# A change to a kernel

A Trainium2 kernel in raw Bass. Each change is traced through the code before it is run; then its result is given, and at the end why.

## The inputs

From the reference program:

~~~python
kernel_name = 'mk_xattn_ffn_d2_seqx_r8_e70cd4'
~~~

The reference program's inputs, by name, type and shape:

~~~text
x: float32 [8, 128, 128]
ctx_1024: float32 [8, 128, 128]
mask_BxSxS2_ik1: int32 [8, 128, 128]
mask_1x1xSxS2_ik1: int32 [1, 1, 128, 128]
L0_xattn_Wq: float32 [128, 128]
L0_xattn_Wk: float32 [128, 128]
L0_xattn_Wv: float32 [128, 128]
L0_xattn_Wo: float32 [128, 128]
L0_ffn_w_gate: float32 [512, 128]
L0_ffn_w_up: float32 [512, 128]
L0_ffn_w_down: float32 [128, 512]
L1_xattn_Wq: float32 [8, 8]
L1_xattn_Wk: float32 [8, 8]
L1_xattn_Wv: float32 [8, 8]
L1_xattn_Wo: float32 [128, 128]
L1_xattn_bo: float32 [128]
L1_ffn_W1: float32 [8, 256, 128]
L1_ffn_b1: float32 [8, 256]
L1_ffn_W2: float32 [8, 128, 256]
L1_ffn_b2: float32 [8, 128]
L1_ffn_Wg: float32 [8, 128]
L1_ffn_bg: float32 [8]
~~~

## The kernel

This version passes the check below. Parts that the changes do not touch are left out, as marked.

~~~python
from contextlib import ExitStack
import concourse.bass as bass
from concourse import mybir
F32 = mybir.dt.float32
BF16 = mybir.dt.bfloat16
I32 = mybir.dt.int32
ALU = mybir.AluOpType
ACT = mybir.ActivationFunctionType
AX = mybir.AxisListType
P = 128
NB = 8
H, DH = 16, 8
UNITS = 2 * NB
GROUPS = H // 2
PARTS = 6
HALF = 64
HROWS = PARTS * DH
ROWS = HALF + HROWS
MROWS = ROWS + 6
INNER = 512
E, HID = 8, 256
ZCH = E * HID // P
MASKED = -(2.0 ** 100)
KSLOTS = 5
EPS = 1e-5
ROUND = 12582912.0
QMAX = 127.0
ATTN_SCALE = (DH ** -0.5, P ** -0.5)
C_ID, C_IOTA, C_FROM1, C_FROM2 = 0, P, P + E, P + 1 + E
C_N = P + 2 + E
BANK = {"max": "A", "gate": "A", "up": "A", "y": "A", "exp": "B", "z": "B", "xT": "P", "q": "P", "fxT": "P",
        "mxT": "P", "kv": "X", "hT": "X", "down": "X", "logit": "X", "wm": "X", "qb": "Q", "qs": "Q",
        "pv": "O", "oT": "O", "aT": "O", "wo": "O"}
RING = {"A": 2, "B": 2, "P": 1, "X": 1, "Q": 1, "O": 1}
READERS = {"max": ("dve.max",), "gate": ("dve.z1",), "up": ("dve.up",), "y": ("dve.y",), "exp": ("act.exp",),
           "z": ("act.z",), "xT": ("act.xT",), "q": ("dve.rq",), "fxT": ("act.fxT",), "mxT": ("act.mxT",),
           "kv": ("dve.rk",), "hT": ("act.hT",), "down": ("dve.dn",), "logit": ("dve.lg",), "wm": ("dve.wm",),
           "qb": ("act.qb",), "qs": ("act.qs",), "pv": ("act.pv",), "oT": ("dve.at",), "aT": ("act.aT",),
           "wo": ("dve.wo",)}
UNIT_ORDER = ((0, 0), (0, 1), (0, 2), (0, 3), (0, 4), (0, 5), (0, 6), (1, 0), (0, 7), (1, 1), (1, 2),
              (1, 3), (1, 4), (1, 5), (1, 6), (1, 7))
ATTENTION = (
    ("dve.st", 1),
    ("dve.ag", 1, "dve.st"),
    ("pool.pw", 1, "dve.ag"),
    ("dve.nm", 1, "pool.pw"),
    ("pe.kv", 1),
    ("act.kh", 1, "pe.kv"),
    ("act.v", 1, "pe.kv"),
# ... lines 50 to 86 left out
STEPS = (
# ... lines 88 to 135 left out
ONCE = (
# ... lines 137 to 145 left out
ONCE_FOR = {(0, "pe.gate"): ("dve.wc",), (0, "pe.up"): ("dve.wc",), (0, "pe.down"): ("dve.wc",),
            (0, "dve.qc"): ("dve.wm",), (1, "pe.max"): ("pool.m1",), (1, "pe.y"): ("dve.bp",)}
TIME = {
# ... lines 149 to 173 left out
SLOTS = {"dve.nm": ((2, "pe.xT"),), "act.kh": ((2, "sp.ks"),), "act.v": ((KSLOTS, "pe.pv"),),
# ... lines 175 to 179 left out
LAYER_SLOTS = (
    {"dve.fn": ((2, "dve.xr"),), "dve.xr": ((2, "dve.xq"),), "dve.xq": ((2, "pe.fxT"),),
     "act.fxT": ((2, "pe.gate"), (2, "pe.up")), "act.th": ((1, "dve.z1"),), "dve.z1": ((1, "dve.up"),),
     "dve.up": ((2, "dve.hr"),), "dve.hr": ((1, "dve.hq"),), "dve.hq": ((2, "pe.hT"),), "act.hT": ((2, "pe.down"),)},
    {"dve.fn": ((2, "pe.mxT"),), "act.mxT": ((2, "pe.z"), (2, "pe.logit")), "act.z": ((2, "pe.y"),),
     "dve.y": ((2, "pool.sum"),), "pool.sum": ((2, "sp.out"),)},
)
ARRIVES = {"dve.st": (4.2, 7.2), "pe.kv": (5.0, 7.2), "dve.mk": (10.5, 10.5), "dve.ws": (12.0, 12.5, 13.0),
           "pool.m1": (13.5,), "pool.xb": (15.0,), "dve.bp": (16.0,), "pe.logit": (21.0,), "pe.xT": (5.0,)}
AFTER_LAYER0 = ("dve.st", "pool.xb")
LATENCY = 0.1
SAME = 0.03
PATIENCE = 0.01
START = (-36, -22, 2, -46, 42, 62, 14, 36, 63, 53, 102, 61, 36, 4, 44, -80)
BIAS = (
    {"dve.ws": 21, "pe.wm": 27, "dve.wm": -76, "dve.wa": -25, "dve.wb": -2, "dve.wc": -27, "pool.m1": 72,
     "dve.bp": 103, "dve.mk": 206, "dve.st": -36, "dve.ag": 3, "pool.pw": 163, "dve.nm": -12, "pe.kv": 75,
     "act.kh": 74, "act.v": 103, "dve.rk": 22, "pool.km": -15, "pool.kl": 41, "sp.ks": -36, "pe.xT": 26,
     "act.xT": 88, "pe.q": -127, "act.qh": 105, "dve.rq": -49, "pool.qm": -169, "pool.ql": -174,
     "pe.qs": -10, "act.qs": -193, "pe.max": -27, "dve.max": -24, "dve.m1": -114, "dve.mr": 38,
     "dve.m2": -157, "dve.m3": -14, "pe.qb": -112, "act.qb": 208, "pe.exp": -128, "act.exp": 12,
     "pe.pv": 35, "act.pv": -60, "pe.oT": -227, "dve.rd": 7, "dve.at": -147, "pe.aT": -35, "act.aT": -83,
     "pe.wo": -104, "dve.wo": -135, "dve.fs": 25, "dve.fa": -120, "pool.fp": 20, "dve.fn": -50,
     "dve.q0": -270, "dve.qa": -67, "dve.qi": 207, "dve.qc": -69, "dve.xr": 35, "dve.xq": 309,
     "pe.fxT": -26, "act.fxT": -89, "pe.gate": 18, "act.th": -26, "dve.z1": 55, "pe.up": 38, "dve.up": 152,
     "dve.h0": 42, "dve.h1": -186, "dve.h2": -13, "dve.h3": 44, "dve.hr": -29, "dve.hq": -109,
     "pe.hT": -149, "act.hT": -42, "pe.down": 39, "dve.dn": 23},
    {"pool.xb": -21, "dve.st": 76, "dve.ag": -117, "pool.pw": -44, "dve.nm": -106, "pe.kv": 170,
     "act.kh": 230, "act.v": 195, "dve.rk": -61, "pool.km": 27, "pool.kl": 24, "sp.ks": -208, "pe.xT": -78,
     "act.xT": -61, "pe.q": -67, "act.qh": -166, "dve.rq": -109, "pool.qm": -27, "pool.ql": -166,
     "pe.qs": 170, "act.qs": 84, "pe.max": -179, "dve.max": -60, "dve.m1": -109, "dve.mr": -126,
     "dve.m2": -125, "dve.m3": -236, "pe.qb": -35, "act.qb": -16, "pe.exp": 105, "act.exp": -28,
     "pe.pv": -69, "act.pv": -101, "pe.oT": 25, "dve.rd": 178, "dve.at": 95, "pe.aT": -21, "act.aT": -247,
     "pe.wo": -134, "dve.wo": -4, "dve.fs": -47, "dve.fa": -50, "pool.fp": -208, "dve.fn": -77,
     "pe.mxT": 165, "act.mxT": 73, "pe.logit": 57, "dve.lg": 257, "dve.t8": 34, "dve.td": -6,
     "dve.ti": -252, "dve.tc": 56, "act.e": -24, "dve.c1": 28, "dve.c2": -62, "dve.c3": -66, "dve.c4": -81,
     "dve.c5": -50, "pe.z": 73, "act.z": -89, "pe.y": 208, "dve.y": -160, "pool.sum": 175, "sp.out": 22},
)
def steps_of(n):
    return (ONCE if n == 0 else ()) + STEPS[UNIT_ORDER[n][0]]
def plan():
    number = {unit: n for n, unit in enumerate(UNIT_ORDER)}
    parts = [{s[0]: s[1] for s in ONCE + steps} for steps in STEPS]
    queues = {}
# ... lines 224 to 233 left out
    def ready(name, n, i, before):
        l, b = UNIT_ORDER[n]
        needs = [(s, n, -(-(i + 1) * parts[l][s] // parts[l][name]) - 1) for s in before]
        for ring, reader in SLOTS.get(name, ()):
            if n >= ring:
                needs.append((reader, n - ring, parts[0][reader] - 1))
        for ring, reader in LAYER_SLOTS[l].get(name, ()):
            if b >= ring:
                needs.append((reader, number[l, b - ring], parts[l][reader] - 1))
        if name in AFTER_LAYER0 and l == 1:
            needs.append(("dve.dn", number[0, b], 0))
        if b == 0:
            needs += [(s, 0, parts[0][s] - 1) for s in ONCE_FOR.get((l, name), ())]
        if name == "dve.bp" and i:
            needs.append((name, n, i - 1))
        if name.startswith("pe."):
            bank = BANK[name[3:]]
# ... lines 251 to 274 left out
        first, t, name, engine = best
# ... lines 276 to 283 left out
def build(nc, x, ctxT, mask0, mask0T, mask1, mask1T, w0q, w0kv, w0o, w1q, w1kv, w1o, bo,
# ... lines 285 to 288 left out
    def place(name, n):
        return n if name in in_attention else units[n][1] if name not in {s[0] for s in ONCE} else 0
    fills, before = {}, {}
# ... lines 292 to 296 left out
    with ExitStack() as ctx:
        def sb(name, shape, dt=F32):
            return ctx.enter_context(nc.sbuf_tensor(name, shape, dt))
        def sem(name):
            return ctx.enter_context(nc.semaphore(name))
        banks = {k: [ctx.enter_context(nc.psum_tensor(f"ps_{k}{i}", [P, 512], F32)) for i in range(RING[k])]
                 for k in "ABPQOX"}
        done = {name: sem("done_" + name.replace(".", "_")) for name in counts if not name.startswith("sp.")}
        def psum(name, u, i=0):
            return banks[BANK[name]][before[name, u, i][0]]
        def after(eng, step, u, i=None):
            eng.wait_ge(done[step], u * counts[step] + (counts[step] if i is None else i + 1))
        def ends(ins, step):
            ins.then_inc(done[step], 1)
        def wait_free(eng, name, u, i=0):
            last = before[name, u, i][1]
            if last is not None:
                for reader in READERS[last[0]]:
                    after(eng, reader, last[1], last[2])
        def wait_landed(eng, n):
            eng.wait_ge(ks_landed[n % 2], 16 * (n // 2 + 1))
# ... lines 318 to 320 left out
        m0_i = sb("m0_i", [P, NB, P], I32)
        m0T_i = sb("m0T_i", [P, NB, P], I32)
        m1_i = sb("m1_i", [P, P], I32)
        m1T_i = sb("m1T_i", [P, P], I32)
# ... lines 325 to 328 left out
        wq_sb = [sb(f"wq{l}_sb", [P, P]) for l in range(2)]
        wkv_sb = [sb(f"wkv{l}_sb", [P, 2 * P]) for l in range(2)]
        wo_sb = [sb(f"wo{l}_sb", [P, P]) for l in range(2)]
        bo_sb = sb("bo_sb", [P, P])
        wf_sb = sb("wf_sb", [P, 3, INNER])
# ... lines 334 to 338 left out
        w1_sb = sb("w1_sb", [P, ZCH, P])
        w2_sb = sb("w2_sb", [P, ZCH, P])
        b1_sb = sb("b1_sb", [P, ZCH])
        b2_sb = sb("b2_sb", [P, E * P])
        b2_f = sb("b2_f", [P, E * P])
        b2_h = sb("b2_h", [P, E * P], BF16)
        b2_p = sb("b2_p", [P, E * P], BF16)
        gT_sb = sb("gT_sb", [P, E])
        gb_sb = sb("gb_sb", [P, E])
        cst_sb = sb("cst_sb", [P, C_N])
        id_b = sb("id_b", [P, P], BF16)
        rows3 = sb("rows3", [P, P], BF16)
        ones = sb("ones", [P, P])
        ident = cst_sb[:, C_ID:C_ID + P]
        iota = cst_sb[:, C_IOTA:C_IOTA + E]
        st6 = sb("st6", [P, 4, NB, 6])
        mv = sb("mv", [P, 4, NB, 2])
        hv = sb("hv", [P, 4, NB, 1])
        ry = sb("ry", [P, 4, NB, 1])
        half = sb("half", [P, 1])
        xh = sb("xh", [P, 2, P])
        fh = sb("fh", [P, 2, 2, P])
        xT = sb("xT", [P, 2, P])
        qst = sb("qst", [P, 3, GROUPS, P], BF16)
        kst = sb("kst", [P, 2, 2, GROUPS, P], BF16)
        qr = sb("qr", [P, 2, P])
        kr = sb("kr", [P, 2, P])
# ... lines 366 to 370 left out
        nm = sb("nm", [P, 2, H])
# ... lines 372 to 376 left out
        fs = sb("fs", [P, NB, 16])
        xr = sb("xr", [P, 2, P])
        xq = sb("xq", [P, 2, P], BF16)
        xqT = sb("xqT", [P, 2, P], BF16)
        th = sb("th", [P, INNER])
        z1 = sb("z1", [P, INNER])
        z2 = sb("z2", [P, 2, INNER])
        hr = sb("hr", [P, INNER])
        hq = sb("hq", [P, 2, INNER], BF16)
        hqT = sb("hqT", [P, 2, 4, P], BF16)
        mxT = sb("mxT", [P, 2, P])
        lg = sb("lg", [P, NB, 4, E])
        top_i = sb("top_i", [P, NB, E], mybir.dt.uint32)
        ls = sb("ls", [P, NB, 12])
        comb = sb("comb", [P, NB, E])
        hid = sb("hid", [P, 2, ZCH, P])
        yc = sb("yc", [P, 2, E, P])
        out_sb = sb("out_sb", [P, 2, P])
        s_cst, s_x0, s_x, s_ctx0, s_ctx, s_wq, s_wkv, s_w1, s_wo, s_b2, s_moe = [sem(n + "_in") for n in (
            "cst", "x0", "x", "ctx0", "ctx", "w0q", "w0kv", "w1", "w0o", "b2", "moe")]
        s_mask, s_mask1 = [sem("mask0_in"), sem("mask0T_in")], [sem("mask1_in"), sem("mask1T_in")]
        s_wf = [sem(f"wf_in{k}") for k in range(3)]
        zeros_ready, ones_ready, id_ready = sem("zeros_ready"), sem("ones_ready"), sem("id_ready")
        bank_zero, last_out_ready, last_sum = sem("bank_zero"), sem("last_out_ready"), sem("last_sum")
        ks_landed = [sem("ks_landed0"), sem("ks_landed1")]
        s_out = [sem("out_stored0"), sem("out_stored1")]
        var_ready, small_ready = sem("var_ready"), sem("small_ready")
        sum_ready = sem("sum_ready")
        def q_parts(n, first, parts):
            st = qst[:, n % 3, :, :].rearrange("p g (j c) -> p (g j) c", j=2)
            return st[:, :, first * DH:(first + parts) * DH].rearrange("p h (c r) -> p h c r", c=parts)
        def k_part(n, odd, part):
            base = kst[:, n % 2, :, :, :]
            row = [list(d) for d in base.ap][0]
            at = base.offset + (2 * part + odd) * DH
            return bass.AP(base.tensor, at, [row, [P, GROUPS], [GROUPS * P + HALF, 2], [1, DH]])
        def k_copies(n, odd, j, first=0, parts=3):
            st = kst[:, n % 2, j, :, HALF * j:HALF * j + HROWS].rearrange("p g (c t r) -> p g c t r", c=3, t=2)
            return st[:, :, first:first + parts, odd, :]
        def grp(ap):
            return ap.rearrange("p (h r) -> p h r", h=H)
        def copies(ap, parts):
            return grp(ap).unsqueeze(2).broadcast_to([P, H, parts, DH])
        def by_pair(ap):
            return ap.rearrange("p (g j r) -> p g j r", g=GROUPS, j=2)
        def key_copies(ap, j, parts):
            return by_pair(ap)[:, :, j, :].unsqueeze(2).broadcast_to([P, GROUPS, parts, DH])
        def head_max(n):
            st = qst[:, n % 3, :, ROWS:MROWS].rearrange("p g (j c) -> p g j c", j=2)
            return st, mx[:, n % 2, :].rearrange("p (g j) -> p g j", j=2), nm[:, n % 2, :].rearrange(
                "p (g j) -> p g j", j=2)
        block = ctx.enter_context(nc.Block())
        @block.sync
        def _(sp):
            sp.dma_start(x_sb[:, 0, :], x[0]).then_inc(s_x0, 16)
            sp.dma_start(cst_sb[:, :], cst).then_inc(s_cst, 16)
            sp.dma_start(x_sb[:, 1:NB, :], x[1:NB].rearrange("b t d -> t b d")).then_inc(s_x, 16)
            sp.dma_start(m0_i[:, :, :], mask0.rearrange("b q k -> q b k")).then_inc(s_mask[0], 16)
            sp.dma_start(m0T_i[:, :, :], mask0T).then_inc(s_mask[1], 16)
            sp.dma_start(wo_sb[0][:, :], w0o).then_inc(s_wo, 16)
            for k, src in enumerate((wg, wu, wd)):
                sp.dma_start(wf_sb[:, k, :], src).then_inc(s_wf[k], 16)
            sp.dma_start(m1_i[:, :], mask1).then_inc(s_mask1[0], 16)
            sp.dma_start(m1T_i[:, :], mask1T).then_inc(s_mask1[1], 16)
            for dst, src in ((wq_sb[1], w1q), (wkv_sb[1], w1kv), (wo_sb[1], w1o),
                             (bo_sb, bo.partition_broadcast(P))):
                sp.dma_start(dst[:, :], src).then_inc(s_w1, 16)
            sp.dma_start(b2_sb[0:3, :], mb2.partition_broadcast(3)).then_inc(s_b2, 16)
            sp.dma_start(w1_sb[:, :, :], m1T).then_inc(s_moe, 16)
            sp.dma_start(w2_sb[:, :, :], m2T).then_inc(s_moe, 16)
            sp.dma_start(b1_sb[:, :], mb1).then_inc(s_moe, 16)
            sp.dma_start(gT_sb[:, :], gT).then_inc(s_moe, 16)
            sp.dma_start(gb_sb[:, :], gb.partition_broadcast(P)).then_inc(s_moe, 16)
            for name, n, _ in order["sp"]:
                b = units[n][1]
                if name == "ks":
                    after(sp, "pool.kl", n)
                    if n >= KSLOTS:
                        after(sp, "pe.exp", n - KSLOTS)
                    if n >= 2:
                        wait_landed(sp, n - 2)
                    sp.dma_start_transpose(kblk[:, n % KSLOTS, :, :, :].rearrange("p j g k -> p (j g) k"),
                                           kst[:, n % 2, :, :, :].rearrange("p j g c -> p (j g c)")
                                           ).then_inc(ks_landed[n % 2], 16)
                if name == "out":
                    if b < NB - 1:
                        after(sp, "pool.sum", b)
                    else:
                        sp.wait_ge(last_out_ready, 1)
                    sp.dma_start(out[b], out_sb[:, b % 2, :]).then_inc(s_out[b % 2], 16)
            for stored in s_out:
                sp.wait_ge(stored, 8 * NB)
        @block.gpsimd
        def _(pool):
            zeros = lambda ap: pool.memset(ap.bitcast(F32), 0.0)
            small, sums = [0], [0]
            def power(k, b, step, u):
                pool.tensor_scalar(hv[:, k, b, 0:1], mv[:, k, b, 1:2], EPS, None, ALU.add).then_inc(var_ready, 1)
                small[0] += 1
                pool.wait_ge(var_ready, small[0])
                ends(pool.tensor_tensor(ry[:, k, b, :], hv[:, k, b, 0:1], half[:, :], ALU.pow), step)
            def sum_part(ins):
                ins.then_inc(sum_ready, 1)
                sums[0] += 1
                pool.wait_ge(sum_ready, sums[0])
            pool.memset(half[:, :], -0.5).then_inc(small_ready, 1)
            for i in range(2):
                zeros(kst[:, i, :, :, :]).then_inc(small_ready, 1)
            zeros(qst[:, 0, :, :])
            pool.wait_ge(small_ready, 3)
            for i in range(2):
                for j in range(2):
                    pool.memset(kst[:, i, j, :, ROWS + 3 * j:ROWS + 3 * j + 3], 1.0).then_inc(zeros_ready, 1)
            pool.memset(v_sb[:, :, :, DH:DH + 1], 1.0).then_inc(zeros_ready, 1)
            pool.memset(ones[:, :], 1.0).then_inc(ones_ready, 1)
            pool.memset(rows3[:, :], 0.0).then_inc(small_ready, 1)
            pool.memset(b2_p[:, :], 0.0)
            zeros(qst[:, 1:3, :, :]).then_inc(zeros_ready, 1)
            pool.wait_ge(small_ready, 4)
            pool.memset(rows3[0:3, :], 1.0).then_inc(ones_ready, 1)
            for name, n, i in order["pool"]:
                l, b = units[n]
                if name == "pw":
                    after(pool, "dve.ag", n)
                    power(2 * l, b, "pool.pw", n)
                if name == "fp":
                    after(pool, "dve.fa", n)
                    power(2 * l + 1, b, "pool.fp", n)
                if name == "km":
                    after(pool, "dve.rk", n)
                    for j in range(2):
                        ins = pool.tensor_copy(k_copies(n, 0, j, 1, 2), key_copies(kr[:, n % 2, :], j, 2))
                    ends(ins, "pool.km")
                if name == "kl":
                    after(pool, "pool.km", n)
                    ends(pool.tensor_tensor(k_part(n, 0, 0), by_pair(kr[:, n % 2, :]), k_part(n, 0, 1),
                                            ALU.subtract), "pool.kl")
                if name == "qm":
                    after(pool, "dve.rq", n)
                    ends(pool.tensor_copy(q_parts(n, 3, 2), copies(qr[:, n % 2, :], 2)), "pool.qm")
                if name == "ql":
                    after(pool, "pool.qm", n)
                    ends(pool.tensor_tensor(q_parts(n, 5, 1)[:, :, 0, :], grp(qr[:, n % 2, :]),
                                            q_parts(n, 3, 1)[:, :, 0, :], ALU.subtract), "pool.ql")
                if name == "m1":
                    for src in s_mask1:
                        pool.wait_ge(src, 16)
                    pool.tensor_scalar(m1_b[:, :], m1_i[:, :], 0.0, MASKED, ALU.is_equal, ALU.mult)
                    ends(pool.tensor_scalar(m1T_b[:, :], m1T_i[:, :], 0.0, MASKED, ALU.is_equal, ALU.mult), "pool.m1")
                if name == "xb":
                    if b == 0:
                        pool.wait_ge(s_w1, 64)
                    after(pool, "dve.dn", b)
                    ends(pool.tensor_tensor(xb_sb[:, b, :], x_sb[:, b, :], bo_sb[:, :], ALU.add), "pool.xb")
# ... lines 531 to 539 left out
        def _(pe):
            def maxima_scores(n, i):
                l, b = units[n]
                if i == 0:
                    after(pe, "act.qs", n)
                    wait_landed(pe, n)
                    if l == 0:
                        after(pe, "dve.mk", b)
                    elif b == 0:
                        after(pe, "pool.m1", 0)
                wait_free(pe, "max", n, i)
                o = psum("max", n, i)
                m = (m0_b[:, b, :] if l == 0 else m1_b[:, :]).unsqueeze(1).broadcast_to([P, 4, P])
                pe.matmul(o[:, :].rearrange("p (h k) -> p h k", h=4), id_b[:, :], m, start=True, stop=False)
                for g in (2 * i, 2 * i + 1):
                    mm = pe.matmul(o[:, 256 * (g % 2):256 * (g % 2) + 256].rearrange("p (j k) -> p j k", j=2),
                                   qT[0:ROWS, n % 2, g, :], kblk[0:ROWS, n % KSLOTS, :, g, :],
                                   start=False, stop=(g % 2 == 1))
                ends(mm, "pe.max")
            def shifted_scores(n, i):
                l, b = units[n]
                if i == 0:
                    after(pe, "act.qb", n)
                wait_free(pe, "exp", n, i)
                o = psum("exp", n, i)
                m = (m0T_b[:, b, :] if l == 0 else m1T_b[:, :]).unsqueeze(1).broadcast_to([P, 4, P])
                pe.matmul(o[:, :].rearrange("p (h k) -> p h k", h=4), id_b[:, :], m, start=True, stop=False)
                for h in range(4 * i, 4 * i + 4):
                    mm = pe.matmul(o[:, P * (h % 4):P * (h % 4 + 1)], kblk[0:MROWS, n % KSLOTS, h % 2, h // 2, :],
                                   qmT[0:MROWS, n % 2, h // 2, :], start=False, stop=(h % 4 == 3))
                ends(mm, "pe.exp")
            def turn(name, u, src, idn, dt=F32):
                wait_free(pe, name, u)
                o = psum(name, u)
                o = o[:, 0:P] if dt == F32 else o[:, 0:P // 2].bitcast(BF16)
                ends(pe.transpose(o, src, idn), "pe." + name)
            def stack(name, n, rows):
                wait_free(pe, name, n)
                o = psum(name, n)[:, :].bitcast(BF16)
                for g in range(GROUPS):
                    mm = pe.transpose(o[0:rows, g * P:(g + 1) * P], qst[:, n % 3, g, 0:rows], id_b[:, :])
                ends(mm, "pe." + name)
            pe.wait_ge(s_cst, 16)
            pe.wait_ge(id_ready, 1)
            for name, n, i in order["pe"]:
                l, b = units[n]
                if name == "kv":
                    if n == 0:
                        pe.wait_ge(s_wkv, 16)
# ... lines 589 to 591 left out
                    if (l, b) == (1, 0):
                        pe.wait_ge(s_w1, 64)
                    wait_free(pe, "kv", n)
                    ends(pe.matmul(psum("kv", n)[:, 0:2 * P], ctx_sb[:, b, :], wkv_sb[l][:, :], start=True, stop=True),
                         "pe.kv")
                if name == "xT":
                    after(pe, "dve.nm", n)
                    turn("xT", n, xh[:, n % 2, :], ident)
                if name == "q":
                    if n == 0:
                        pe.wait_ge(s_wq, 16)
                    if (l, b) == (1, 0):
                        pe.wait_ge(s_w1, 64)
                    after(pe, "act.xT", n)
                    wait_free(pe, "q", n)
                    ends(pe.matmul(psum("q", n)[:, 0:P], xT[:, n % 2, :], wq_sb[l][:, :], start=True, stop=True), "pe.q")
                if name == "qs":
                    after(pe, "pool.ql", n)
                    stack("qs", n, ROWS)
                if name == "max": maxima_scores(n, i)
                if name == "qb":
                    after(pe, "dve.m3", n)
                    stack("qb", n, MROWS)
                if name == "exp": shifted_scores(n, i)
                if name == "pv":
                    after(pe, "act.v", n)
                    after(pe, "act.exp", n)
                    wait_free(pe, "pv", n)
                    if n == 0:
                        pe.wait_ge(bank_zero, 1)
# ... lines 622 to 627 left out
                if name == "oT":
                    after(pe, "act.pv", n)
                    wait_free(pe, "oT", n)
                    o = psum("oT", n)
                    for g in range(4):
# ... lines 633 to 637 left out
                if name == "wo":
                    if n == 0:
                        pe.wait_ge(s_wo, 16)
                    after(pe, "act.aT", n)
                    wait_free(pe, "wo", n)
                    ends(pe.matmul(psum("wo", n)[:, 0:P], aT_sb[:, n % 2, :], wo_sb[l][:, :], start=True, stop=True),
                         "pe.wo")
                if name == "wm":
                    after(pe, "dve.ws", 0)
                    pe.wait_ge(ones_ready, 1)
                    wait_free(pe, "wm", 0)
                    ends(pe.matmul(psum("wm", 0)[:, 0:3], ones[:, :], wf_sum[:, :], start=True, stop=True), "pe.wm")
                if name == "fxT":
# ... lines 651 to 660 left out
                if name == "hT":
                    after(pe, "dve.hq", b)
                    wait_free(pe, "hT", b)
                    o = psum("hT", b)[:, 0:256].bitcast(BF16)
                    for c in range(4):
                        mm = pe.transpose(o[:, c * P:(c + 1) * P], hq[:, b % 2, c * P:(c + 1) * P], id_b[:, :])
                    ends(mm, "pe.hT")
                if name == "down":
                    if b == 0:
                        after(pe, "dve.wc", 0, 2)
                    after(pe, "act.hT", b)
                    wait_free(pe, "down", b)
                    for c in range(4):
                        mm = pe.matmul(psum("down", b)[:, 0:P], hqT[:, b % 2, c, :], wf_q[:, 2, c * P:(c + 1) * P],
# ... lines 675 to 679 left out
                if name == "logit":
                    if b == 0:
                        pe.wait_ge(s_moe, 80)
                    after(pe, "act.mxT", b)
                    wait_free(pe, "logit", b)
                    ends(pe.matmul(psum("logit", b)[:, 0:E], mxT[:, b % 2, :], gT_sb[:, :], start=True, stop=True),
                         "pe.logit")
                if name == "z":
                    if b == 0 and i == 0:
                        pe.wait_ge(s_moe, 80)
                    if i == 0:
                        after(pe, "act.mxT", b)
# ... lines 692 to 696 left out
                if name == "y":
                    if b == 0 and i == 0:
                        after(pe, "dve.bp", 0)
                        pe.wait_ge(ones_ready, 2)
                    wait_free(pe, "y", b, i)
                    o = psum("y", b, i)
# ... lines 703 to 710 left out
        def _(act):
            def evacuate(step, dst, src):
                ends(act.activation(dst, src, ACT.Copy), step)
            def words(step, dst, src):
                ends(act.copy(dst.rearrange("p g k -> p (g k)").bitcast(I32), src.bitcast(I32)), step)
            act.dma_start(wkv_sb[0][:, :], w0kv).then_inc(s_wkv, 16)
            act.dma_start(ctx_sb[:, 0, :], ctxT[:, 0, :]).then_inc(s_ctx0, 16)
            act.dma_start(wq_sb[0][:, :], w0q).then_inc(s_wq, 16)
            act.dma_start(ctx_sb[:, 1:NB, :], ctxT[:, 1:NB, :]).then_inc(s_ctx, 16)
            for name, n, i in order["act"]:
                l, b = units[n]
                if name == "kh":
                    after(act, "pe.kv", n)
                    if n >= 2:
                        wait_landed(act, n - 2)
                    else:
                        act.wait_ge(zeros_ready, 5)
                    for j in range(2):
                        ins = act.activation(k_copies(n, 1, j), key_copies(psum("kv", n)[:, 0:P], j, 3), ACT.Copy)
                    ends(ins, "act.kh")
                if name == "v":
                    after(act, "pe.kv", n)
                    if n >= KSLOTS:
                        after(act, "pe.pv", n - KSLOTS)
                    else:
                        act.wait_ge(zeros_ready, 5)
                    evacuate("act.v", v_sb[:, n % KSLOTS, :, 0:DH],
                             psum("kv", n)[:, P:2 * P].rearrange("p (h d) -> p h d", h=H))
                if name == "xT":
                    after(act, "pe.xT", n)
                    if n >= 2:
                        after(act, "pe.q", n - 2)
                    evacuate("act.xT", xT[:, n % 2, :], psum("xT", n)[:, 0:P])
                if name == "qh":
                    after(act, "pe.q", n)
                    if n >= 3:
                        after(act, "pe.qb", n - 3)
                    elif n:
                        act.wait_ge(zeros_ready, 6)
                    else:
                        act.wait_ge(zeros_ready, 5)
                    evacuate("act.qh", q_parts(n, 0, 3), copies(psum("q", n)[:, 0:P], 3))
                if name == "qs":
                    after(act, "pe.qs", n)
                    if n >= 2:
                        after(act, "pe.max", n - 2)
                    words("act.qs", qT[0:ROWS, n % 2, :, :], psum("qs", n)[0:ROWS, :])
                if name == "qb":
                    after(act, "pe.qb", n)
# ... lines 760 to 806 left out
                if name == "z":
                    if b == 0 and i == 0:
                        act.wait_ge(s_moe, 80)
                    after(act, "pe.z", b, i)
                    if b >= 2 and i == 0:
# ... lines 812 to 817 left out
        def _(dve):
            last = [0]
            def last_part(ins):
                last[0] += 1
                ins.then_inc(last_sum, 1)
                dve.wait_ge(last_sum, last[0])
            def weight_means():
                after(dve, "pe.wm", 0)
                last_part(dve.tensor_scalar(wf_mean[:, :], psum("wm", 0)[:, 0:3], 1.0 / (P * INNER), EPS,
                                            ALU.mult, ALU.max))
                dve.reciprocal(wf_inv[:, :], wf_mean[:, :])
                dve.tensor_scalar(wf_gu[:, 0:1], wf_mean[:, 0:1], 0.5 / QMAX, None, ALU.mult)
                ends(dve.tensor_scalar(wf_gu[:, 1:2], wf_mean[:, 0:1], wf_mean[:, 1:2], 0.5 / QMAX / QMAX,
                                       ALU.mult, ALU.mult), "dve.wm")
            def bias_part(i):
                r3 = lambda ap: ap[0:3, :]
                sel = (C_FROM1, C_FROM2)[i // 2 % 2]
                if i == 0:
                    dve.wait_ge(s_b2, 16)
                    dve.wait_ge(ones_ready, 2)
                else:
                    after(dve, "dve.bp", 0, i - 1)
                src = b2_sb if i < 2 else b2_f
                if i == 4:
                    ends(dve.tensor_copy(r3(b2_p), r3(b2_f)), "dve.bp")
                elif i % 2 == 0:
                    ends(dve.tensor_copy(r3(b2_h), r3(src)), "dve.bp")
# ... lines 845 to 847 left out
            def sum_last(i):
                b, e = NB - 1, 4 * i
                y = yc[:, b % 2, :, :]
                after(dve, "dve.y", b, i)
                last_part(dve.tensor_tensor(y[:, e:e + 2, :], y[:, e:e + 2, :], y[:, e + 2:e + 4, :], ALU.add))
                last_part(dve.tensor_tensor(y[:, e, :], y[:, e, :], y[:, e + 1, :], ALU.add))
                if i == 0:
                    last_part(dve.tensor_tensor(y[:, 0, :], y[:, 0, :], x_sb[:, b, :], ALU.add))
                else:
                    dve.wait_ge(s_out[b % 2], 16 * (b // 2))
                    dve.tensor_tensor(out_sb[:, b % 2, :], y[:, 0, :], y[:, 4, :], ALU.add).then_inc(last_out_ready, 1)
            dve.wait_ge(s_cst, 16)
            dve.tensor_copy(id_b[:, :], ident).then_inc(id_ready, 1)
            dve.memset(banks["O"][0][:, :], 0.0).then_inc(bank_zero, 1)
            for name, n, i in order["dve"]:
                l, b = units[n]
                f = lambda c: fs[:, b, c:c + 1]
                L = lambda c: lg[:, b, c, :]
                s = lambda c: ls[:, b, c:c + 1]
                if name == "st":
                    if l == 1:
                        after(dve, "dve.dn", b)
                    elif b < 2:
                        dve.wait_ge(s_x if b else s_x0, 16)
                    ends(dve.bn_stats(st6[:, 2 * l, b, :], x_sb[:, b, :]), "dve.st")
                if name == "ag":
                    after(dve, "dve.st", n)
                    ends(dve.bn_aggr(mv[:, 2 * l, b, :], st6[:, 2 * l, b, :]), "dve.ag")
                if name == "nm":
                    after(dve, "pool.pw", n)
                    if n >= 2:
                        after(dve, "pe.xT", n - 2)
                    ends(dve.tensor_scalar(xh[:, n % 2, :], x_sb[:, b, :], mv[:, 2 * l, b, 0:1], ry[:, 2 * l, b, :],
                                           ALU.subtract, ALU.mult), "dve.nm")
                if name == "mk":
                    if b == 0:
                        for src in s_mask:
                            dve.wait_ge(src, 16)
                    dve.tensor_scalar(m0_b[:, b, :], m0_i[:, b, :], 0.0, MASKED, ALU.is_equal, ALU.mult)
                    ends(dve.tensor_scalar(m0T_b[:, b, :], m0T_i[:, b, :], 0.0, MASKED, ALU.is_equal, ALU.mult), "dve.mk")
                if name == "rk":
                    after(dve, "act.kh", n)
                    after(dve, "act.v", n)
                    if n >= 2:
                        after(dve, "pool.kl", n - 2)
                    ends(dve.tensor_tensor(by_pair(kr[:, n % 2, :]), by_pair(psum("kv", n)[:, 0:P]), k_part(n, 1, 0),
                                           ALU.subtract), "dve.rk")
# ... lines 895 to 947 left out
                    ends(dve.tensor_tensor(x_sb[:, b, :], psum("wo", n)[:, 0:P], res, ALU.add), "dve.wo")
# ... lines 949 to 992 left out
                    ends(dve.scalar_tensor_tensor(out=z1[:, :], in0=th[:, :], scalar=1.0, in1=psum("gate", b)[:, :],
                                                  op0=ALU.add, op1=ALU.mult), "dve.z1")
# ... lines 995 to 999 left out
                    ends(dve.tensor_tensor(z2[:, b % 2, :], z1[:, :], psum("up", b)[:, :], ALU.mult), "dve.up")
# ... lines 1001 to 1026 left out
                    ends(dve.scalar_tensor_tensor(out=x_sb[:, b, :], in0=psum("down", b)[:, 0:P], scalar=f(13),
                                                  in1=x_sb[:, b, :], op0=ALU.mult, op1=ALU.add), "dve.dn")
                if name == "lg":
                    after(dve, "pe.logit", b)
                    if b == 0:
                        dve.wait_ge(s_moe, 80)
                    ends(dve.tensor_tensor(L(0), psum("logit", b)[:, 0:E], gb_sb[:, :], ALU.add), "dve.lg")
                if name == "t8":
# ... lines 1035 to 1073 left out
                if name == "ws":
                    dve.wait_ge(s_wf[i], 16)
                    ends(dve.tensor_reduce(wf_sum[:, i:i + 1], wf_sb[:, i, :], AX.X, ALU.add,
                                           apply_absolute_value=True), "dve.ws")
# ... lines 1078 to 1089 left out
_ORDER = ["x", "ctxT", "mask0", "mask0T", "mask1", "mask1T", "w0q", "w0kv", "w0o", "w1q", "w1kv", "w1o", "bo",
          "wg", "wu", "wd", "m1T", "mb1", "m2T", "mb2", "gT", "gb", "cst"]
def kernel(**inputs):
# ... lines 1093 to 1096 left out
    def per_head(w):
        big = np.zeros((P, P), w.dtype)
        for h in range(H):
            big[h * DH:(h + 1) * DH, h * DH:(h + 1) * DH] = w.T
        return big
# ... lines 1102 to 1133 left out
    for name in _ORDER:
        v = np.ascontiguousarray(data[name])
        arrays[f"in_{name}"] = v
        args.append(nc.dram_tensor(f"in_{name}", v.shape, mybir.dt.from_np(v.dtype), kind="ExternalInput").ap())
    args.append(nc.dram_tensor("out_y", (NB, P, P), F32, kind="ExternalOutput").ap())
# ... lines 1139 to 1142 left out
~~~

## The check

Each version is built for the chip and then run in the instruction-level simulator with its race detector on. The run must end, and the outputs must be finite and agree with the reference within bounds. A version can fail by a data race, a semaphore race, a deadlock, NaN or inf, wrong values, a read of memory that it has not written, or a refusal by the build. The simulator fills memory that was never written with NaN and refuses most reads of bytes that still belong to an earlier tile.

## Change 1, to the kernel above

~~~diff
--- before.py
+++ after.py
@@ -37,8 +37,8 @@
            "kv": ("dve.rk",), "hT": ("act.hT",), "down": ("dve.dn",), "logit": ("dve.lg",), "wm": ("dve.wm",),
            "qb": ("act.qb",), "qs": ("act.qs",), "pv": ("act.pv",), "oT": ("dve.at",), "aT": ("act.aT",),
            "wo": ("dve.wo",)}
-UNIT_ORDER = ((0, 0), (0, 1), (0, 2), (0, 3), (0, 4), (0, 5), (0, 6), (1, 0), (0, 7), (1, 1), (1, 2),
-              (1, 3), (1, 4), (1, 5), (1, 6), (1, 7))
+UNIT_ORDER = ((0, 0), (0, 1), (0, 2), (0, 3), (0, 4), (0, 5), (1, 0), (0, 6), (1, 1), (1, 2), (0, 7), (1, 3),
+              (1, 4), (1, 5), (1, 6), (1, 7))
 ATTENTION = (
     ("dve.st", 1),
     ("dve.ag", 1, "dve.st"),
@@ -184,36 +184,17 @@
     {"dve.fn": ((2, "pe.mxT"),), "act.mxT": ((2, "pe.z"), (2, "pe.logit")), "act.z": ((2, "pe.y"),),
      "dve.y": ((2, "pool.sum"),), "pool.sum": ((2, "sp.out"),)},
 )
-ARRIVES = {"dve.st": (4.2, 7.2), "pe.kv": (5.0, 7.2), "dve.mk": (10.5, 10.5), "dve.ws": (12.0, 12.5, 13.0),
-           "pool.m1": (13.5,), "pool.xb": (15.0,), "dve.bp": (16.0,), "pe.logit": (21.0,), "pe.xT": (5.0,)}
+ARRIVES = {"dve.st": (3.3, 7.2), "pe.kv": (3.7, 7.2), "dve.mk": (7.0, 7.0, 15.0), "dve.ws": (17.0, 17.5, 18.0),
+           "pool.m1": (21.0,), "pool.xb": (24.0,), "dve.bp": (24.0,), "pe.logit": (34.0,), "pe.xT": (3.5,)}
+AFTER_KEYS = {"dve.mk": (2, 1), "dve.ws": (0, 1), "pool.m1": (0, 2), "dve.bp": (0, 2)}
 AFTER_LAYER0 = ("dve.st", "pool.xb")
 LATENCY = 0.1
 SAME = 0.03
 PATIENCE = 0.01
-START = (-36, -22, 2, -46, 42, 62, 14, 36, 63, 53, 102, 61, 36, 4, 44, -80)
+START = (0, 10, 20, 30, 40, 50, 60, 70, 80, 90, 100, 110, 120, 130, 140, 150)
 BIAS = (
-    {"dve.ws": 21, "pe.wm": 27, "dve.wm": -76, "dve.wa": -25, "dve.wb": -2, "dve.wc": -27, "pool.m1": 72,
-     "dve.bp": 103, "dve.mk": 206, "dve.st": -36, "dve.ag": 3, "pool.pw": 163, "dve.nm": -12, "pe.kv": 75,
-     "act.kh": 74, "act.v": 103, "dve.rk": 22, "pool.km": -15, "pool.kl": 41, "sp.ks": -36, "pe.xT": 26,
-     "act.xT": 88, "pe.q": -127, "act.qh": 105, "dve.rq": -49, "pool.qm": -169, "pool.ql": -174,
-     "pe.qs": -10, "act.qs": -193, "pe.max": -27, "dve.max": -24, "dve.m1": -114, "dve.mr": 38,
-     "dve.m2": -157, "dve.m3": -14, "pe.qb": -112, "act.qb": 208, "pe.exp": -128, "act.exp": 12,
-     "pe.pv": 35, "act.pv": -60, "pe.oT": -227, "dve.rd": 7, "dve.at": -147, "pe.aT": -35, "act.aT": -83,
-     "pe.wo": -104, "dve.wo": -135, "dve.fs": 25, "dve.fa": -120, "pool.fp": 20, "dve.fn": -50,
-     "dve.q0": -270, "dve.qa": -67, "dve.qi": 207, "dve.qc": -69, "dve.xr": 35, "dve.xq": 309,
-     "pe.fxT": -26, "act.fxT": -89, "pe.gate": 18, "act.th": -26, "dve.z1": 55, "pe.up": 38, "dve.up": 152,
-     "dve.h0": 42, "dve.h1": -186, "dve.h2": -13, "dve.h3": 44, "dve.hr": -29, "dve.hq": -109,
-     "pe.hT": -149, "act.hT": -42, "pe.down": 39, "dve.dn": 23},
-    {"pool.xb": -21, "dve.st": 76, "dve.ag": -117, "pool.pw": -44, "dve.nm": -106, "pe.kv": 170,
-     "act.kh": 230, "act.v": 195, "dve.rk": -61, "pool.km": 27, "pool.kl": 24, "sp.ks": -208, "pe.xT": -78,
-     "act.xT": -61, "pe.q": -67, "act.qh": -166, "dve.rq": -109, "pool.qm": -27, "pool.ql": -166,
-     "pe.qs": 170, "act.qs": 84, "pe.max": -179, "dve.max": -60, "dve.m1": -109, "dve.mr": -126,
-     "dve.m2": -125, "dve.m3": -236, "pe.qb": -35, "act.qb": -16, "pe.exp": 105, "act.exp": -28,
-     "pe.pv": -69, "act.pv": -101, "pe.oT": 25, "dve.rd": 178, "dve.at": 95, "pe.aT": -21, "act.aT": -247,
-     "pe.wo": -134, "dve.wo": -4, "dve.fs": -47, "dve.fa": -50, "pool.fp": -208, "dve.fn": -77,
-     "pe.mxT": 165, "act.mxT": 73, "pe.logit": 57, "dve.lg": 257, "dve.t8": 34, "dve.td": -6,
-     "dve.ti": -252, "dve.tc": 56, "act.e": -24, "dve.c1": 28, "dve.c2": -62, "dve.c3": -66, "dve.c4": -81,
-     "dve.c5": -50, "pe.z": 73, "act.z": -89, "pe.y": 208, "dve.y": -160, "pool.sum": 175, "sp.out": 22},
+    {},
+    {},
 )
 def steps_of(n):
     return (ONCE if n == 0 else ()) + STEPS[UNIT_ORDER[n][0]]
@@ -242,6 +223,8 @@
                 needs.append((reader, number[l, b - ring], parts[l][reader] - 1))
         if name in AFTER_LAYER0 and l == 1:
             needs.append(("dve.dn", number[0, b], 0))
+        if name in AFTER_KEYS and b >= AFTER_KEYS[name][0]:
+            needs.append(("sp.ks", AFTER_KEYS[name][1], 0))
         if b == 0:
             needs += [(s, 0, parts[0][s] - 1) for s in ONCE_FOR.get((l, name), ())]
         if name == "dve.bp" and i:
@@ -356,6 +339,7 @@
         hv = sb("hv", [P, 4, NB, 1])
         ry = sb("ry", [P, 4, NB, 1])
         half = sb("half", [P, 1])
+        warm = sb("warm", [P, 1])
         xh = sb("xh", [P, 2, P])
         fh = sb("fh", [P, 2, 2, P])
         xT = sb("xT", [P, 2, P])
@@ -394,13 +378,14 @@
         out_sb = sb("out_sb", [P, 2, P])
         s_cst, s_x0, s_x, s_ctx0, s_ctx, s_wq, s_wkv, s_w1, s_wo, s_b2, s_moe = [sem(n + "_in") for n in (
             "cst", "x0", "x", "ctx0", "ctx", "w0q", "w0kv", "w1", "w0o", "b2", "moe")]
-        s_mask, s_mask1 = [sem("mask0_in"), sem("mask0T_in")], [sem("mask1_in"), sem("mask1T_in")]
+        s_mask, s_mask1 = [sem(f"mask0{k}_in{i}") for i in range(2) for k in ("", "T")], [sem("mask1_in"), sem("mask1T_in")]
         s_wf = [sem(f"wf_in{k}") for k in range(3)]
         zeros_ready, ones_ready, id_ready = sem("zeros_ready"), sem("ones_ready"), sem("id_ready")
         bank_zero, last_out_ready, last_sum = sem("bank_zero"), sem("last_out_ready"), sem("last_sum")
         ks_landed = [sem("ks_landed0"), sem("ks_landed1")]
         s_out = [sem("out_stored0"), sem("out_stored1")]
-        var_ready, small_ready = sem("var_ready"), sem("small_ready")
+        var_ready, small_ready, half_ready = sem("var_ready"), sem("small_ready"), sem("half_ready")
+        kst_zero, qst_zero, b2_zero = sem("kst_zero"), sem("qst_zero"), sem("b2_zero")
         sum_ready = sem("sum_ready")
         def q_parts(n, first, parts):
             st = qst[:, n % 3, :, :].rearrange("p g (j c) -> p (g j) c", j=2)
@@ -431,22 +416,31 @@
             sp.dma_start(x_sb[:, 0, :], x[0]).then_inc(s_x0, 16)
             sp.dma_start(cst_sb[:, :], cst).then_inc(s_cst, 16)
             sp.dma_start(x_sb[:, 1:NB, :], x[1:NB].rearrange("b t d -> t b d")).then_inc(s_x, 16)
-            sp.dma_start(m0_i[:, :, :], mask0.rearrange("b q k -> q b k")).then_inc(s_mask[0], 16)
-            sp.dma_start(m0T_i[:, :, :], mask0T).then_inc(s_mask[1], 16)
-            sp.dma_start(wo_sb[0][:, :], w0o).then_inc(s_wo, 16)
-            for k, src in enumerate((wg, wu, wd)):
-                sp.dma_start(wf_sb[:, k, :], src).then_inc(s_wf[k], 16)
-            sp.dma_start(m1_i[:, :], mask1).then_inc(s_mask1[0], 16)
-            sp.dma_start(m1T_i[:, :], mask1T).then_inc(s_mask1[1], 16)
-            for dst, src in ((wq_sb[1], w1q), (wkv_sb[1], w1kv), (wo_sb[1], w1o),
-                             (bo_sb, bo.partition_broadcast(P))):
-                sp.dma_start(dst[:, :], src).then_inc(s_w1, 16)
-            sp.dma_start(b2_sb[0:3, :], mb2.partition_broadcast(3)).then_inc(s_b2, 16)
-            sp.dma_start(w1_sb[:, :, :], m1T).then_inc(s_moe, 16)
-            sp.dma_start(w2_sb[:, :, :], m2T).then_inc(s_moe, 16)
-            sp.dma_start(b1_sb[:, :], mb1).then_inc(s_moe, 16)
-            sp.dma_start(gT_sb[:, :], gT).then_inc(s_moe, 16)
-            sp.dma_start(gb_sb[:, :], gb.partition_broadcast(P)).then_inc(s_moe, 16)
+            def masks(part, first, last):
+                sp.dma_start(m0_i[:, first:last, :], mask0[first:last].rearrange("b q k -> q b k")
+                             ).then_inc(s_mask[2 * part], 16)
+                sp.dma_start(m0T_i[:, first:last, :], mask0T[:, first:last, :]).then_inc(s_mask[2 * part + 1], 16)
+            def later_loads(n):
+                if n == 0:
+                    sp.dma_start(wo_sb[0][:, :], w0o).then_inc(s_wo, 16)
+                if n == 1:
+                    masks(1, 2, NB)
+                    for k, src in enumerate((wg, wu, wd)):
+                        sp.dma_start(wf_sb[:, k, :], src).then_inc(s_wf[k], 16)
+                if n == 2:
+                    sp.dma_start(m1_i[:, :], mask1).then_inc(s_mask1[0], 16)
+                    sp.dma_start(m1T_i[:, :], mask1T).then_inc(s_mask1[1], 16)
+                    for dst, src in ((wq_sb[1], w1q), (wkv_sb[1], w1kv), (wo_sb[1], w1o),
+                                     (bo_sb, bo.partition_broadcast(P))):
+                        sp.dma_start(dst[:, :], src).then_inc(s_w1, 16)
+                    sp.dma_start(b2_sb[0:3, :], mb2.partition_broadcast(3)).then_inc(s_b2, 16)
+                if n == 3:
+                    sp.dma_start(w1_sb[:, :, :], m1T).then_inc(s_moe, 16)
+                    sp.dma_start(w2_sb[:, :, :], m2T).then_inc(s_moe, 16)
+                    sp.dma_start(b1_sb[:, :], mb1).then_inc(s_moe, 16)
+                    sp.dma_start(gT_sb[:, :], gT).then_inc(s_moe, 16)
+                    sp.dma_start(gb_sb[:, :], gb.partition_broadcast(P)).then_inc(s_moe, 16)
+            masks(0, 0, 2)
             for name, n, _ in order["sp"]:
                 b = units[n][1]
                 if name == "ks":
@@ -458,6 +452,7 @@
                     sp.dma_start_transpose(kblk[:, n % KSLOTS, :, :, :].rearrange("p j g k -> p (j g) k"),
                                            kst[:, n % 2, :, :, :].rearrange("p j g c -> p (j g c)")
                                            ).then_inc(ks_landed[n % 2], 16)
+                    later_loads(n)
                 if name == "out":
                     if b < NB - 1:
                         after(sp, "pool.sum", b)
@@ -479,21 +474,20 @@
                 ins.then_inc(sum_ready, 1)
                 sums[0] += 1
                 pool.wait_ge(sum_ready, sums[0])
-            pool.memset(half[:, :], -0.5).then_inc(small_ready, 1)
-            for i in range(2):
-                zeros(kst[:, i, :, :, :]).then_inc(small_ready, 1)
-            zeros(qst[:, 0, :, :])
-            pool.wait_ge(small_ready, 3)
-            for i in range(2):
-                for j in range(2):
-                    pool.memset(kst[:, i, j, :, ROWS + 3 * j:ROWS + 3 * j + 3], 1.0).then_inc(zeros_ready, 1)
+            pool.memset(half[:, :], -0.5).then_inc(half_ready, 1)
             pool.memset(v_sb[:, :, :, DH:DH + 1], 1.0).then_inc(zeros_ready, 1)
             pool.memset(ones[:, :], 1.0).then_inc(ones_ready, 1)
             pool.memset(rows3[:, :], 0.0).then_inc(small_ready, 1)
-            pool.memset(b2_p[:, :], 0.0)
+            for i in range(2):
+                pool.wait_ge(kst_zero, i + 1)
+                for j in range(2):
+                    pool.memset(kst[:, i, j, :, ROWS + 3 * j:ROWS + 3 * j + 3], 1.0).then_inc(zeros_ready, 1)
             zeros(qst[:, 1:3, :, :]).then_inc(zeros_ready, 1)
-            pool.wait_ge(small_ready, 4)
-            pool.memset(rows3[0:3, :], 1.0).then_inc(ones_ready, 1)
+            pool.wait_ge(half_ready, 1)
+            def late_constants():
+                pool.memset(b2_p[:, :], 0.0).then_inc(b2_zero, 1)
+                pool.wait_ge(small_ready, 1)
+                pool.memset(rows3[0:3, :], 1.0).then_inc(ones_ready, 1)
             for name, n, i in order["pool"]:
                 l, b = units[n]
                 if name == "pw":
@@ -511,6 +505,8 @@
                     after(pool, "pool.km", n)
                     ends(pool.tensor_tensor(k_part(n, 0, 0), by_pair(kr[:, n % 2, :]), k_part(n, 0, 1),
                                             ALU.subtract), "pool.kl")
+                    if n == 0:
+                        late_constants()
                 if name == "qm":
                     after(pool, "dve.rq", n)
                     ends(pool.tensor_copy(q_parts(n, 3, 2), copies(qr[:, n % 2, :], 2)), "pool.qm")
@@ -579,8 +575,6 @@
                 for g in range(GROUPS):
                     mm = pe.transpose(o[0:rows, g * P:(g + 1) * P], qst[:, n % 3, g, 0:rows], id_b[:, :])
                 ends(mm, "pe." + name)
-            pe.wait_ge(s_cst, 16)
-            pe.wait_ge(id_ready, 1)
             for name, n, i in order["pe"]:
                 l, b = units[n]
                 if name == "kv":
@@ -595,6 +589,8 @@
                     ends(pe.matmul(psum("kv", n)[:, 0:2 * P], ctx_sb[:, b, :], wkv_sb[l][:, :], start=True, stop=True),
                          "pe.kv")
                 if name == "xT":
+                    if n == 0:
+                        pe.wait_ge(s_cst, 16)
                     after(pe, "dve.nm", n)
                     turn("xT", n, xh[:, n % 2, :], ident)
                 if name == "q":
@@ -606,6 +602,8 @@
                     wait_free(pe, "q", n)
                     ends(pe.matmul(psum("q", n)[:, 0:P], xT[:, n % 2, :], wq_sb[l][:, :], start=True, stop=True), "pe.q")
                 if name == "qs":
+                    if n == 0:
+                        pe.wait_ge(id_ready, 1)
                     after(pe, "pool.ql", n)
                     stack("qs", n, ROWS)
                 if name == "max": maxima_scores(n, i)
@@ -717,6 +715,8 @@
             act.dma_start(ctx_sb[:, 0, :], ctxT[:, 0, :]).then_inc(s_ctx0, 16)
             act.dma_start(wq_sb[0][:, :], w0q).then_inc(s_wq, 16)
             act.dma_start(ctx_sb[:, 1:NB, :], ctxT[:, 1:NB, :]).then_inc(s_ctx, 16)
+            act.wait_ge(half_ready, 1)
+            act.activation(warm[:, :], half[:, :], ACT.Exp)
             for name, n, i in order["act"]:
                 l, b = units[n]
                 if name == "kh":
@@ -724,7 +724,7 @@
                     if n >= 2:
                         wait_landed(act, n - 2)
                     else:
-                        act.wait_ge(zeros_ready, 5)
+                        act.wait_ge(zeros_ready, 2 * n + 3)
                     for j in range(2):
                         ins = act.activation(k_copies(n, 1, j), key_copies(psum("kv", n)[:, 0:P], j, 3), ACT.Copy)
                     ends(ins, "act.kh")
@@ -733,7 +733,7 @@
                     if n >= KSLOTS:
                         after(act, "pe.pv", n - KSLOTS)
                     else:
-                        act.wait_ge(zeros_ready, 5)
+                        act.wait_ge(zeros_ready, 1)
                     evacuate("act.v", v_sb[:, n % KSLOTS, :, 0:DH],
                              psum("kv", n)[:, P:2 * P].rearrange("p (h d) -> p h d", h=H))
                 if name == "xT":
@@ -748,7 +748,7 @@
                     elif n:
                         act.wait_ge(zeros_ready, 6)
                     else:
-                        act.wait_ge(zeros_ready, 5)
+                        act.wait_ge(qst_zero, 1)
                     evacuate("act.qh", q_parts(n, 0, 3), copies(psum("q", n)[:, 0:P], 3))
                 if name == "qs":
                     after(act, "pe.qs", n)
@@ -834,7 +834,7 @@
                 sel = (C_FROM1, C_FROM2)[i // 2 % 2]
                 if i == 0:
                     dve.wait_ge(s_b2, 16)
-                    dve.wait_ge(ones_ready, 2)
+                    dve.wait_ge(b2_zero, 1)
                 else:
                     after(dve, "dve.bp", 0, i - 1)
                 src = b2_sb if i < 2 else b2_f
@@ -856,8 +856,10 @@
                 else:
                     dve.wait_ge(s_out[b % 2], 16 * (b // 2))
                     dve.tensor_tensor(out_sb[:, b % 2, :], y[:, 0, :], y[:, 4, :], ALU.add).then_inc(last_out_ready, 1)
-            dve.wait_ge(s_cst, 16)
-            dve.tensor_copy(id_b[:, :], ident).then_inc(id_ready, 1)
+            zeros = lambda ap: dve.memset(ap.bitcast(F32), 0.0)
+            zeros(kst[:, 0, :, :, :]).then_inc(kst_zero, 1)
+            zeros(qst[:, 0, :, :]).then_inc(qst_zero, 1)
+            zeros(kst[:, 1, :, :, :]).then_inc(kst_zero, 1)
             dve.memset(banks["O"][0][:, :], 0.0).then_inc(bank_zero, 1)
             for name, n, i in order["dve"]:
                 l, b = units[n]
@@ -873,6 +875,9 @@
                 if name == "ag":
                     after(dve, "dve.st", n)
                     ends(dve.bn_aggr(mv[:, 2 * l, b, :], st6[:, 2 * l, b, :]), "dve.ag")
+                    if n == 0:
+                        dve.wait_ge(s_cst, 16)
+                        dve.tensor_copy(id_b[:, :], ident).then_inc(id_ready, 1)
                 if name == "nm":
                     after(dve, "pool.pw", n)
                     if n >= 2:
@@ -880,8 +885,8 @@
                     ends(dve.tensor_scalar(xh[:, n % 2, :], x_sb[:, b, :], mv[:, 2 * l, b, 0:1], ry[:, 2 * l, b, :],
                                            ALU.subtract, ALU.mult), "dve.nm")
                 if name == "mk":
-                    if b == 0:
-                        for src in s_mask:
+                    if b in (0, 2):
+                        for src in s_mask[b:b + 2]:
                             dve.wait_ge(src, 16)
                     dve.tensor_scalar(m0_b[:, b, :], m0_i[:, b, :], 0.0, MASKED, ALU.is_equal, ALU.mult)
                     ends(dve.tensor_scalar(m0T_b[:, b, :], m0T_i[:, b, :], 0.0, MASKED, ALU.is_equal, ALU.mult), "dve.mk")
~~~

### Trace

1. The hunks, in order.
- `UNIT_ORDER`: (1,0) moves to index 6 and (0,7) to index 10.
- `ARRIVES`, `START` and `BIAS` change; `AFTER_KEYS` is new and read by `ready`.
- `warm` [P,1] F32 is new. `s_mask` grows to four semaphores, and `half_ready`, `kst_zero`, `qst_zero`, `b2_zero` are added.
- SP: masks are split into batches 0-1 and 2-7; the other loads move behind key transposes 0 to 3.
- Pool: the zeros of `kst` and `qst[0]` go, and `late_constants` follows `kl` of unit 0.
- PE: the opening waits on `s_cst` and `id_ready` move to `xT` 0 and `qs` 0.
- ACT: one warm Exp; new thresholds in `kh`, `v` and `qh`.
- DVE: zeros of `kst` and `qst[0]`; `id_b` copied after `ag` 0; `bp` waits on `b2_zero`; `mk` waits at b 0 and 2.

2. Unit order. Layer 0 still runs b = 0..7 in order (indices 0-5, 7, 10), and layer 1 runs 0..7 at 6, 8, 9, 11-15. Waits counted by b (`dve.mk`, `dve.dn`, `pool.sum`) therefore keep their order. Each (1,b) follows (0,b): (1,6) is 14 and (0,6) is 7; (1,7) is 15 and (0,7) is 10. `number[l, b - ring]` is computed from the tuple. This closes.

3. Does `zeros_ready` still mean what each reader expects? Only Pool raises it: `v_sb` gives 1, `kst[0]` j=0,1 give 2 and 3, `kst[1]` gives 4 and 5, and `qst[1:3]` gives 6. `act.kh` waits on `2 * n + 3`, so 3 at n=0 and 5 at n=1. `act.v` waits on 1. `qh` at n=1 and n=2 waits on 6. One producer, so no foreign increment can meet a wait.

4. Who zeroes `kst` before the ones go in? DVE raises `kst_zero` to 1 after slot 0 and to 2 after slot 1. Pool does `pool.wait_ge(kst_zero, i + 1)` before the two memsets of slot i. `act.kh` 0 waits for `zeros_ready` 3, which follows the DVE zero through Pool. The transpose of unit 0 follows `pool.kl`, which follows `dve.rk`, `act.kh` and so the ones. For n>=2, `wait_landed` of n-2 guards the reuse. Ordered on all sides.

5. `qst`: slot 0 is zeroed by DVE, and `qh` 0 waits on `qst_zero` 1. Pool's `qm` and `ql` write it after `dve.rq`, which comes after `qh`. Slots 1 and 2 are zeroed by Pool, count 6. Unit 3 reuses slot 0 behind `pe.qb` 0. The memset is SBUF, DVE, F32 view of even bf16 runs, a legal operand.

6. Constants. `half` is written by Pool with `half_ready`; Pool itself waits for 1 before the loop, so `power` reads finished bytes. ACT waits for the same count before `act.activation(warm[:, :], half[:, :], ACT.Exp)`; `warm` has no other printed user. exp(-0.5) is finite. The neighbouring ACT instructions touch other bytes.

7. `rows3`: the full zero raises `small_ready` to 1, Pool waits for 1 and then writes rows 0-2 with 1.0, raising `ones_ready` to 2. `ones` raised it to 1 earlier, which is what `pe.wm` waits for. `pe.y` still waits for 2. `b2_p` is zeroed with `b2_zero`, and `bias_part(0)` waits for it before its writes; `pe.y` follows `dve.bp`. The parts of `bias_part` left out do not alter this order.

8. PE lost its opening waits. `kv` uses `ctx_sb` and `wkv_sb` only. `xT` 0 reads `ident` and waits on `s_cst`. `id_b` is first needed by `stack("qs", 0)`, which waits on `id_ready`; `maxima_scores` follows `act.qs`, and the feed-forward transposes come later still. DVE copies `id_b` after its own `s_cst` wait, placed at `ag` 0, so later DVE readers of `cst_sb` are covered. Could that wait block its own producer? The load is issued by SP before any key transpose, so no.

9. Masks. The comprehension gives indices 0,1 for part 0 and 2,3 for part 1. `masks(0, 0, 2)` raises 0 and 1 to 16; `masks(1, 2, NB)` raises 2 and 3. `mk` at b=0 waits on `s_mask[0:2]` and at b=2 on `s_mask[2:4]`; b=7 follows b=2 on the same queue. Slices [0:2] and [2:8] are disjoint and cover all eight.

10. Can a moved load sit behind a step that waits for it? `wo` is issued after transpose 0, and `pe.wo` 0 depends on that transpose. `mk` b=2 waits for loads after transpose 1: `AFTER_KEYS["dve.mk"]` is (2,1), adding `("sp.ks", 1, 0)`. `dve.ws` has (0,1) and its weights are issued at n==1. `pool.m1` and `dve.bp` have (0,2), issued at n==2. These needs put every DVE or Pool step leading to that transpose earlier in the plan.

11. `s_w1` has no such entry. `pe.kv` of unit 6 reuses the single X bank, so it follows `dve.rk` 5 and `act.kh` 5, and the slot rule `(2, "sp.ks")` puts that behind transpose 3. Transpose 2 is earlier. `pe.q` 6 reuses the single P bank, so it follows `dve.rq` 5 and `act.qh` 5, and the slot rule `(3, "pe.qb")` puts that behind `pe.qb` 2 and so behind transpose 2.

12. `pool.xb` of (1,0) also waits `s_w1` at 64. Its plan need is `dve.dn` of (0,0), whose chain holds `dve.ws` and so transpose 1, not transpose 2 by any printed need. If Pool placed it before `kl` 2, SP would wait for `kl` 2 and Pool for `s_w1`. `dve.dn` (0,0) lies behind a whole attention unit and feed-forward, `ARRIVES` holds `xb` at 24.0, and `START` gives unit 6 a value of 60 against 20. The choosing lines of `plan` are left out; the printed values favour `kl` 2 well ahead.

13. `s_moe` is issued after transpose 3. `pe.logit`, `pe.z`, `act.z` and `dve.lg` of (1,0) follow that unit's attention and hence transpose 6, so nothing circles. All five loads still total 80.

14. `BIAS` is two empty dicts. How a missing name is looked up is in the left-out part of `plan`, so no fault follows from it. Added space is a single four-byte column, and six more semaphores beside one per step stay below the 256 on the core, of which some are reserved.

15. Weighing: every split count and moved constant has its own producer and a matching wait. The riskiest new access is the write of ones into `kst` zeroed by another engine, closed by `pool.wait_ge(kst_zero, i + 1)`. The residue is a hang through `pool.xb` or an unseen lookup in `plan`; neither is shown by the printed lines. The forecast is a pass.

Verdict before the run: it passes the check (chance of passing: 86 in 100).

### Result

The version passed the check.

## Why change 1 passed

A near version deadlocked:

~~~text
DeadlockException: Deadlock detected!
simulate(): machine quiescent with 6 timeline(s) still parked — deadlock:
  Core 0: SP waits for PL, PL waits for SP.
  Core 0: SP is stuck at I-68 (EventSemaphore, just before kernel.py:449): done_pool_kl (Sem118) is 2 and must be >= 3. PL I-217 (TensorTensor, kernel.py:503) would add 1, but comes 8 instructions after I-204, where PL is stuck; 13 more instructions would add to it.
  Core 0: PL is stuck at I-204 (EventSemaphore, just before kernel.py:517): mask1_in (Sem209) is 0 and must be >= 16. SP I-70 (DMACopy, kernel.py:428) would add 16, but comes 2 instructions after I-68, where SP is stuck.
[cut]
~~~

From that version to this one:

~~~diff
--- before.py
+++ after.py
@@ -185,6 +185,7 @@
      "dve.y": ((2, "pool.sum"),), "pool.sum": ((2, "sp.out"),)},
 )
-ARRIVES = {"dve.st": (4.2, 7.2), "pe.kv": (5.0, 7.2), "dve.mk": (10.5, 10.5), "dve.ws": (12.0, 12.5, 13.0),
-           "pool.m1": (13.5,), "pool.xb": (15.0,), "dve.bp": (16.0,), "pe.logit": (21.0,), "pe.xT": (5.0,)}
+ARRIVES = {"dve.st": (3.3, 7.2), "pe.kv": (3.7, 7.2), "dve.mk": (7.0, 7.0, 15.0), "dve.ws": (17.0, 17.5, 18.0),
+           "pool.m1": (21.0,), "pool.xb": (24.0,), "dve.bp": (24.0,), "pe.logit": (34.0,), "pe.xT": (3.5,)}
+AFTER_KEYS = {"dve.mk": (2, 1), "dve.ws": (0, 1), "pool.m1": (0, 2), "dve.bp": (0, 2)}
 AFTER_LAYER0 = ("dve.st", "pool.xb")
 LATENCY = 0.1
@@ -223,4 +224,6 @@
         if name in AFTER_LAYER0 and l == 1:
             needs.append(("dve.dn", number[0, b], 0))
+        if name in AFTER_KEYS and b >= AFTER_KEYS[name][0]:
+            needs.append(("sp.ks", AFTER_KEYS[name][1], 0))
         if b == 0:
             needs += [(s, 0, parts[0][s] - 1) for s in ONCE_FOR.get((l, name), ())]
~~~

The change moves loads out of SP's opening block and places them behind key transposes, so a load now depends on Pool work. SP reaches `later_loads(2)` only after `after(sp, "pool.kl", n)` at n = 2, while `pool.m1` waits for `s_mask1`, which only `later_loads(2)` fills. If Pool's order puts `m1` before `kl` of unit 2, neither can move. That rule comes from the code: a wait may not precede, on its own queue, the work that its producer needs.

The near version did exactly that. SP needed `done_pool_kl` at 3 and had 2. Pool stood at `mask1_in`, at 0, needing 16. SP's DMA I-70 lay behind I-68, and Pool's I-217 behind I-204.

In this version `AFTER_KEYS` holds `"pool.m1": (0, 2)`, and `ready` adds `("sp.ks", AFTER_KEYS[name][1], 0)`. The planner must then place transpose 2, and so `pool.kl` 2, before `m1`. `AFTER_KEYS` gives needs of the same kind to `dve.mk` from b = 2 and `dve.ws` (transpose 1) and to `dve.bp` (transpose 2). The later `ARRIVES` value for `pool.m1` (21.0 for 13.5) only shifts an estimate; whether it alone would avoid the cycle is not run. In the original kernel all these loads were issued before SP's loop, so no such cycle existed.

On a chip. No chip run of this version is shown, and a pass in the simulator leaves that open.

The trace in hindsight. Step 10 decided it: it asked whether a moved load can sit behind a step that waits for it, and closed `pool.m1` with `(0, 2)`, which orders it behind transpose 2, the step that SP could not reach in the near version's message. Step 12 found that `pool.xb` has no entry in `AFTER_KEYS` and rested partly on the left-out choosing lines of `plan`; step 14 left open how an empty `BIAS` is looked up. The pass settles both for this built order in the simulator, though not for another plan. Steps 5, 7, 12 and 13 also lean on left-out step lines or bodies.

To carry over. When loads move behind a step in an issuing queue's loop, check for each wait on them that its own queue first issues everything that step needs, and that the planner is given this as a need and not only as an arrival estimate.
